# A change to a kernel

A Trainium2 kernel in raw Bass. Each change is traced through the code before it is run; then its result is given, and at the end why.

## The inputs

From the reference program:

~~~python
kernel_name = 'mk_flamingo_gated_d4_seqx_r8_903d22'
~~~

The reference program's inputs, by name, type and shape:

~~~text
x: float32 [32, 128, 128]
itok_S_0_31: int32 [128]
ctx_1024: float32 [32, 128, 128]
mask_1x1xSxS2_ik0: int32 [1, 1, 128, 128]
g_xattn: float32 [4]
g_ffn: float32 [4]
L0_ffn_phi_w: float32 [2048, 128]
L0_ffn_phi_b: float32 [2048]
L0_ffn_expert_w: float32 [64, 128, 128]
L0_ffn_expert_b: float32 [64, 128]
L1_xattn_Wq: float32 [128, 128]
L1_xattn_bq: float32 [128]
L1_xattn_Wk: float32 [128, 128]
L1_xattn_bk: float32 [128]
L1_xattn_Wv: float32 [128, 128]
L1_xattn_bv: float32 [128]
L1_xattn_Wo: float32 [128, 128]
L1_xattn_bo: float32 [128]
L1_ffn_centroids: float32 [16, 128]
L1_ffn_expert_biases: float32 [16]
L1_ffn_Wr: float32 [16, 128, 128]
L1_ffn_br: float32 [16, 128]
L1_ffn_Ws: float32 [2, 128, 128]
L1_ffn_bs: float32 [2, 128]
L2_ffn_gate_w: float32 [128, 8]
L2_ffn_w1: float32 [8, 128, 512]
L2_ffn_w2: float32 [8, 512, 128]
L3_xattn_Wq: float32 [128, 128]
L3_xattn_bq: float32 [128]
L3_xattn_Wk: float32 [128, 128]
L3_xattn_bk: float32 [128]
L3_xattn_Wv: float32 [128, 128]
L3_xattn_bv: float32 [128]
L3_xattn_Wo: float32 [128, 128]
L3_xattn_bo: float32 [128]
L3_ffn_gate_w: float32 [128, 8]
L3_ffn_gate_b: float32 [8]
L3_ffn_w1: float32 [8, 128, 512]
L3_ffn_b1: float32 [8, 512]
L3_ffn_w2: float32 [8, 512, 128]
L3_ffn_b2: float32 [8, 128]
~~~

## The kernel

This version passes the check below. Parts that the changes do not touch are left out, as marked.

~~~python
import numpy as np
from contextlib import ExitStack
import concourse.bass as bass
from concourse import mybir
F32 = mybir.dt.float32
F32R = mybir.dt.float32r
BF16 = mybir.dt.bfloat16
I32 = mybir.dt.int32
U32 = mybir.dt.uint32
ALU = mybir.AluOpType
ACT = mybir.ActivationFunctionType
AX = mybir.AxisListType
B, S, D = 32, 128, 128
GB = 4
NG = B // GB
GD = GB * D
# ... lines 17 to 19 left out
H, HD = 16, 8
# ... lines 21 to 30 left out
    def link(self, ins):
        ins.then_inc(self.sem, 1)
        self.k += 1
        self.eng.wait_ge(self.sem, self.base + self.k)
# ... lines 35 to 47 left out
class Stage:
# ... lines 49 to 57 left out
    def sb(self, name, shape, dt=F32):
        return self.ctx.enter_context(self.nc.sbuf_tensor(f"{self.name}_{name}", shape, dt))
    def bank(self, name, dt=F32):
        return self.ctx.enter_context(self.nc.psum_tensor(f"{self.name}_{name}", [128, 512], dt))
# ... lines 62 to 68 left out
        self.st, self.p = st, p
# ... lines 70 to 108 left out
        self.st, self.p = st, p
# ... lines 110 to 138 left out
    def gpsimd(self, eng, n, u):
        nc, p = self.st.nc, self.p
        eng.wait_ge(self.var_ready, n + 2)
        nc.gpsimd.tensor_tensor(p.rstd[:, bass.ds(n * GB, GB)], self.mv[:, u, :, 1], p.mhalf[:, 0:GB], ALU.pow)\
            .then_inc(self.rstd_done, 1)
def over_groups(eng, body, steps=None, per=0):
# ... lines 145 to 153 left out
def over_groups_skewed(eng, body, steps=None, per=0):
# ... lines 155 to 172 left out
def stage_a(nc, p, d):
# ... lines 174 to 176 left out
    with Stage(nc, "A") as st:
# ... lines 178 to 202 left out
        def _(sp):
            sp.dma_start(itok[:], d["itok"]).then_inc(s["tok_in"], 16)
            for g in range(NG):
                sp.dma_start(p.X[:, g * GB:(g + 1) * GB, :], d["x"][:, g * GB:(g + 1) * GB, :]).then_inc(x_in[g], 16)
                if g == 0:
                    sp.dma_start(p.ident[:], d["ident"]).then_inc(s["const_in"], 16)
# ... lines 209 to 230 left out
        def _(g):
            steps = Steps(g, s["g_step"])
            for dst, src in ((graw[:, 0:4], d["g_xattn"]), (graw[:, 4:8], d["g_ffn"])):
                g.dma_start(dst, src.rearrange("(a n) -> a n", a=1).to_broadcast([128, 4])).then_inc(s["g_in"], 16)
# ... lines 235 to 262 left out
        def _(v):
# ... lines 264 to 272 left out
            def guard(n):
                cols = slice(n * GB, (n + 1) * GB)
# ... lines 275 to 303 left out
            for n in range(NG + 2):
# ... lines 305 to 310 left out
                if n >= 2:
                    steps.need(known[n - 2])
                    steps.need(combine(n - 2))
                    cols = slice((n - 2) * GB, (n - 1) * GB)
# ... lines 315 to 367 left out
    def __init__(self, st, p, one=False):
        self.st, self.p, self.at = st, p, int(one)
# ... lines 370 to 402 left out
class SoftUnit:
    def __init__(self, st, size, probs_used, phiT, bias3, every, ring=4, delay=1, banks=2):
        self.st, self.size, self.ng, self.RING, self.delay = st, size, 512 // size, ring, delay
# ... lines 406 to 408 left out
        self.E = [st.sb(f"E{i}", [128, 512]) for i in range(self.RING)]
# ... lines 410 to 415 left out
        self.exp_done = st.sem("exp_done")
        self.sum_done = st.sem("sum_done")
# ... lines 418 to 428 left out
    def scalar_split(self, q):
        cols = slice(q * 512, (q + 1) * 512)
        self.st.nc.scalar.activation(self.hi[:, cols], self.raw[:, cols], ACT.Copy).then_inc(self.phi_hi, 1)
    def vector_split(self, eng, q):
        cols = slice(q * 512, (q + 1) * 512)
# ... lines 434 to 436 left out
    def tensor_logits(self, eng, k, x, p):
        q, bank, last = k % NQ, self.bank(k)[:], k - len(self.banks)
        nc, cols = self.st.nc, slice(q * 512, (q + 1) * 512)
        if last >= 0 and self.shifted(last):
            eng.wait_ge(self.diff_done, self.shifts(last))
        elif last >= 0:
            eng.wait_ge(self.exp_done, last + 1)
# ... lines 444 to 448 left out
        ins = nc.tensor.matmul(bank, xhi, self.lo[:, cols], start=False, stop=self.bias3 is None)
# ... lines 450 to 452 left out
    def vector(self, eng, k):
        nc, before = self.st.nc, k - self.delay
        lg = self.bank(k)[:].rearrange("p (n q) -> p n q", q=self.size)
        eng.wait_ge(self.logits_ready, k + 1)
        nc.vector.tensor_reduce(self.m[:, k % 4, :], lg, AX.X, ALU.max, negate=True).then_inc(self.max_done, 1)
        if before >= 0:
            self.vector_sum(eng, before)
        if self.shifted(k):
            eng.wait_ge(self.max_done, k + 1)
            eng.wait_ge(self.probs_used, k + 1)
            nc.vector.tensor_tensor(self.grouped(k), lg, self.m[:, k % 4, :].unsqueeze(2)
                                    .to_broadcast([128, self.ng, self.size]), ALU.add).then_inc(self.diff_done, 1)
        if before >= 0:
            self.vector_inverse(eng, before)
    def vector_sum(self, eng, k):
        eng.wait_ge(self.exp_done, k + 1)
        eng.wait_ge(self.probs_ready, k + 1)
        self.st.nc.vector.tensor_reduce(self.r[:, k % 2, :], self.grouped(k), AX.X, ALU.add).then_inc(self.sum_done, 1)
    def vector_inverse(self, eng, k):
        r = self.r[:, k % 2, :]
        eng.wait_ge(self.sum_done, k + 1)
        self.st.nc.vector.reciprocal(r, r).then_inc(self.inverse_done, 1)
    def scalar_exp(self, eng, k):
        nc, e = self.st.nc, self.E[k % self.RING]
        if self.shifted(k):
            eng.wait_ge(self.diff_done, self.shifts(k))
            nc.scalar.activation(e[:], e[:], ACT.Exp).then_inc(self.exp_done, 1)
# ... lines 480 to 482 left out
        for g in range(self.ng):
            cols = slice(g * self.size, (g + 1) * self.size)
            ins = nc.scalar.activation(e[:, cols], self.bank(k)[:, cols], ACT.Exp, bias=self.m[:, k % 4, g:g + 1])
        ins.then_inc(self.exp_done, 1)
    def gpsimd(self, eng, k):
        e = self.grouped(k)
        eng.wait_ge(self.inverse_done, k + 1)
        self.st.nc.gpsimd.tensor_tensor(e, e, self.r[:, k % 2, :].unsqueeze(2)
                                        .to_broadcast([128, self.ng, self.size]), ALU.mult).then_inc(self.probs_ready, 1)
NQ = NE_L0 // 512
UG = GB * NQ
def stage_b1(nc, p, d, XtT):
    LAG, DELAY = 5, 2
    NU = NG * UG
    FOLD = [3 * UG + 4 * q + 4 for q in range(NQ)]
    CLEAR = [5 * UG + 4 * q for q in range(NHG)]
    with Stage(nc, "B1") as st:
# ... lines 500 to 508 left out
        def _(sp):
            sp.dma_start(p.phiT[1][:], d["phiT_slots"]).then_inc(slots_in, 16)
            sp.dma_start(p.row0, d["phiT_slots"][0:1, :].to_broadcast([128, NE_L0])).then_inc(slots_in, 16)
# ... lines 512 to 520 left out
        def _(g):
            nc.gpsimd.memset(zero[:], 0.0).then_inc(consts, 1)
            credit(g, (soft.probs_ready, 2))
            for k in range(NU):
# ... lines 525 to 530 left out
                if k in FOLD:
# ... lines 532 to 535 left out
                    cols = slice(q * 512, (q + 1) * 512)
# ... lines 537 to 576 left out
        def _(t):
# ... lines 578 to 582 left out
            def dispatch(k):
                t.wait_ge(soft.probs_ready, k + 3)
                nc.tensor.matmul(acc[k % NQ][:], front.xn[k // UG % 2][:, k % UG // NQ, :], soft.E[k % soft.RING][:],
                                 start=False, stop=False, skip_group_check=True).then_inc(probs_used, 1)
            for k in range(NU):
# ... lines 588 to 590 left out
                cols = slice(w // NQ * 128, (w // NQ + 1) * 128)
# ... lines 592 to 601 left out
def stage_mid(nc, p, d, XtT, yn):
    NC = NE_L0 // 128
    HC = NC // 2
    with Stage(nc, "M") as st:
# ... lines 606 to 703 left out
        def _(t):
# ... lines 705 to 717 left out
            def experts(q):
# ... lines 719 to 721 left out
                for c in range(4 * q, 4 * q + 4):
                    cols = slice((c % 4) * 128, (c % 4 + 1) * 128)
# ... lines 724 to 736 left out
def stage_b2(nc, p, d, yn, Yt):
    LAG, DELAY = 4, 2
    NU = NG * UG
    with Stage(nc, "B2") as st:
        front, tail = FrontHalves(st, p, one=True), Tail(st, p)
# ... lines 742 to 752 left out
        def _(sp):
# ... lines 754 to 758 left out
            for r, i in enumerate((0, 1, 0)):
                for h4 in range(NHG):
                    sp.dma_start(p.KS[0][r * HW + h4 * HD:r * HW + (h4 + 1) * HD, :, h4, :].bitcast(F32),
                                 p.keys_d[i].rearrange("(g h p) k -> h p g k", g=NHG, h=NHG)[h4]).then_inc(k_in, 16)
            sp.wait_ge(k_in, 16 * 3 * NHG)
# ... lines 764 to 836 left out
        def _(t):
# ... lines 838 to 855 left out
            for k in range(NU):
# ... lines 857 to 859 left out
                cols = slice(w // NQ * 128, (w // NQ + 1) * 128)
# ... lines 861 to 873 left out
NHG = 4
HW = NHG * HD
class Route:
    R = B * S
    W = D + 1
    NT = B * TOPK * S // 128 + NX - 1
# ... lines 880 to 882 left out
        self.st, self.p, nc = st, p, st.nc
# ... lines 884 to 905 left out
    def fill(self, sp, d):
        for dst, src in ((self.tables[:], d["F3_tables"]), (self.strict[:], d["strict"]),
                         (self.rw[0:1, :], d["F3_rb"]), (self.rw[1:128, :], d["F3_rW"][1:128, :]),
                         (self.rw0[1:128, :], d["F3_rW"][0:1, :].to_broadcast([127, NX]))):
            sp.dma_start(dst, src).then_inc(self.table_in, 16)
        for e in range(NX):
            for i in range(4):
                at = e * self.R + i * 1024
                sp.dma_start(self.xs_d[at:at + 1024, :], d["F3_fill"][e * 1024:(e + 1) * 1024, :]).then_inc(self.filled, 16)
# ... lines 915 to 937 left out
    def complete(self, g, m):
        nc, u = self.st.nc, m % 2
        g.wait_ge(self.xr_ready, m + 1)
        nc.gpsimd.tensor_copy(self.XR[u][:, :, 1, 1:D], self.XR[u][:, :, 0, 1:D]).then_inc(self.xr_copied, 1)
        for c in range(TOPK):
            nc.gpsimd.tensor_copy(self.XR[u][:, :, c, D], self.ids[:, c, m * GB:(m + 1) * GB]).then_inc(self.xr_copied, 1)
# ... lines 944 to 962 left out
    def ranks(self, t, m, bank):
        nc, M = self.st.nc, self.M16[m % 2]
        t.wait_ge(self.M_ready, m + 1)
        nc.tensor.matmul(bank[:, 0:GB * NX], self.strict16[:], M[:].rearrange("p b e -> p (b e)"), start=True, stop=False,
                         skip_group_check=True)
        for j in range(GB):
            ins = nc.tensor.matmul(bank[:, (j + 1) * NX:(GB + 1) * NX].rearrange("p (b e) -> p b e", e=NX), self.ones16[:],
                                   M[:, j:j + 1, :].to_broadcast([128, GB - j, NX]), start=False, stop=(j == GB - 1),
                                   skip_group_check=True)
        return ins
    PICKS, PARTS = 13, 18
    def choose(self, m, i, bank):
        nc, u = self.st.nc, m % 2
        cols = slice(m * GB, (m + 1) * GB)
# ... lines 977 to 994 left out
        if i == 12:
            return nc.vector.tensor_tensor(self.M16[u][:], self.oh[:, 0, cols, :], self.oh[:, 1, cols, :], ALU.add)
        if i == 13:
            return nc.vector.tensor_tensor(work[:], bank[:, 0:GB * NX].rearrange("p (b e) -> p b e", e=NX),
                                           self.base[:].unsqueeze(1).to_broadcast([128, GB, NX]), ALU.add)
        if i == 14:
            return nc.vector.tensor_tensor(self.base[:], self.base[:], bank[:, GB * NX:(GB + 1) * NX], ALU.add)
        if i == 15:
            return nc.vector.tensor_tensor(picked[:], self.oh[:, :, cols, :], work[:].unsqueeze(1)
                                           .to_broadcast([128, TOPK, GB, NX]), ALU.mult)
        if i == 16:
            return nc.vector.tensor_reduce(self.place[u][:], picked[:], AX.X, ALU.add)
        return nc.vector.tensor_copy(self.slot[u][:], self.place[u][:])
def stage_attn(nc, p, d, name, gate, rope, first, route=None, keyed=False):
# ... lines 1009 to 1016 left out
    NU = NG * UG
# ... lines 1018 to 1038 left out
    with Stage(nc, name) as st:
# ... lines 1040 to 1052 left out
        mi, mneg = st.sb("mi", [128, 128], I32), st.sb("mneg", [128, 128], BF16)
        t1 = {k: st.sb(f"t1{k}", [128, GD]) for k in "qk"}
        t2 = {k: st.sb(f"t2{k}", [128, GD]) for k in "qk"} if rope else None
        hi = {k: st.sb(f"{k}hi", [128, GD], F32R) for k in "qk"}
# ... lines 1057 to 1067 stand in the diff
            xrT = st.sb("xrT", [128, GD])
            wr, wb, b1r = st.sb("wr", [128, FF]), st.sb("wb", [128, FF]), st.sb("b1r", [1, FF])
            wf = st.sb("wf", [128, FF])
        aux = [st.bank(f"aux{i}") for i in range(2)]
        sc = [st.bank(f"sc{i}") for i in range(2)]
        pt = [st.bank(f"pt{i}") for i in range(2)]
        pp = [st.bank(f"pp{i}") for i in range(2)]
# ... lines 1075 to 1081 stand in the diff
        NW, NO = 3 if rope else 2, 2
        split_d = {k: [nc.dram_tensor(f"{name}_{k}split{u}", (2, 128, GD), F32, kind="Internal").ap() for u in range(2)]
                   for k in "qk"}
        def need_bank(eng, a):
# ... lines 1086 to 1093 left out
        def q_landed(n):
            return 16 * 3 * (NHG if n % 2 == 0 else 0) + 16 * 3 * (n // 2 + n % 2)
        def diagonal(t, at):
            return bass.AP(t.tensor, at, [t.ap[0], [HW, NHG], [128 + HD, NHG], [1, HD]])
        def spread_q(eng, u):
            for r, i in enumerate((0, 0, 1)):
                eng.dma_start(QS[u][r * HW:(r + 1) * HW, :, :].bitcast(F32),
                              split_d["q"][u][i].rearrange("(g p) k -> p g k", g=NHG)).then_inc(s_qin[u], 16)
        block = st.block()
        @block.sync
        def _(sp):
# ... lines 1105 to 1107 left out
            if keyed:
                credit(sp, (s["k_put"], 32), (s_kin[0], 16 * 3 * NHG))
# ... lines 1110 to 1114 left out
            sp.dma_start(bo[:], d[f"{name}_bo"].to_broadcast([128, 128])).then_inc(s["o_in"], 16)
# ... lines 1116 to 1118 left out
            def spread(n):
                u = n % 2
                if n >= 2:
                    sp.wait_ge(s["sc_ready"], (n - 1) * UG)
                    sp.wait_ge(s_qin[u], q_landed(n - 2))
                    sp.wait_ge(s_kin[u], 16 * 3 * NHG * (n // 2))
# ... lines 1125 to 1129 left out
            def put_keys(n):
# ... lines 1131 to 1135 left out
                for r, i in enumerate((0, 1, 0)):
                    for h4 in range(NHG):
                        sp.dma_start(p.KS[u][r * HW + h4 * HD:r * HW + (h4 + 1) * HD, :, h4, :].bitcast(F32),
                                     split_d["k"][u][i].rearrange("(g h p) k -> h p g k", g=NHG, h=NHG)[h4])\
                            .then_inc(s_kin[u], 16)
            def load_weights(e):
# ... lines 1142 to 1144 left out
                sp.dma_start(wb[:], d["F3_w1"][0:1, e, :].to_broadcast([128, FF])).then_inc(s["wr_in"], 16)
# ... lines 1146 to 1149 left out
            for n in range(NG):
                if n < 2:
                    sp.wait_ge(s["zeroed"], n + 1)
# ... lines 1153 to 1165 left out
        def _(g):
            def zero(u):
                if first and u:
                    nc.gpsimd.memset(p.KS[u][:].bitcast(F32), 0.0).then_inc(s["zeroed"], 1)
                else:
                    g.sem_inc(s["zeroed"], 1)
            def split(k, n):
                if rope:
                    g.wait_ge(s[k + "_taken"], n + 1)
                    nc.gpsimd.tensor_tensor(t1[k][:], t1[k][:], t2[k][:], ALU.add).then_inc(s[k + "_sum"], 1)
                g.wait_ge(s[k + "_hi"], n + 1)
                nc.gpsimd.tensor_tensor(lo[k][:], t1[k][:], hi[k][:].bitcast(F32), ALU.subtract)\
                    .then_inc(s[k + "_split"], 1)
            def zero_rest(u):
                nc.gpsimd.memset(QS[u][3 * HW:128, :, :].bitcast(F32), 0.0).then_inc(s["QS_zeroed"], 1)
# ... lines 1181 to 1185 left out
            else:
                split("k", 0)
            split("q", 0)
            g.wait_ge(s["q_split"], 1)
            zero_rest(0)
            g.wait_ge(s["QS_zeroed"], 1)
            zero(1)
            g.wait_ge(s["zeroed"], 2)
            zero_rest(1)
            g.wait_ge(s["QS_zeroed"], 2)
            def fold(e):
                g.wait_ge(s["wr_in"], 48 * (e + 1))
                if e:
                    g.wait_ge(route.w1_put, 16 * e)
                nc.gpsimd.tensor_tensor(wf[:], wr[:], wb[:], ALU.subtract).then_inc(s["w_diff"], 1)
                g.wait_ge(s["w_diff"], e + 1)
                nc.gpsimd.tensor_copy(wf[0:1, :], b1r[:]).then_inc(s["w_folded"], 1)
            def scatter_between(m, n, w, puts):
                if not (route and 0 <= m < NG - 2):
# ... lines 1205 to 1228 stand in the diff
            tail.gpsimd(g, NG - 1, (NG - 1) % 2)
        @block.vector
        def _(v):
            steps = Steps(v, s["v_step"])
            credit(v, (tail.var_ready, 1))
            def normalise(n):
                for j in range(GB):
                    b = n * GB + j
                    ins = nc.vector.tensor_scalar(xn[n % 2][:, j, :], p.X[:, b, :], p.mean[:, b:b + 1], p.rstd[:, b:b + 1],
# ... lines 1238 to 1245 left out
            def take(use, n):
# ... lines 1247 to 1251 left out
                elif use == "v":
                    if n >= 2:
                        v.wait_ge(s["av_done"], (n - 1) * UG)
                    else:
                        v.wait_ge(s["VZ_zeroed"], n + 1)
                    for j in range(GB):
                        vz = VZ[u][:, j, :]
                        ins = nc.vector.tensor_copy(diagonal(vz, vz.offset), bank[:, j * 128:(j + 1) * 128]
                                                    .rearrange("p (t g d) -> p t g d", t=NHG, g=NHG))
                    steps.link(ins)
                    v.sem_inc(s["v_ready"], 1)
                    v.sem_inc(free(a), 1)
                else:
# ... lines 1265 to 1267 left out
                    if rope:
                        dst, table = (t2[k], "sin" + k) if use[1:] else (t1[k], "cos" + k)
                        ins = nc.vector.scalar_tensor_tensor(
                            dst[:].rearrange("p (a s) -> p a s", a=GB), bank[:].rearrange("p (a s) -> p a s", a=GB),
                            bias["b" + use][:, 0:1], tab[table][:].unsqueeze(1).to_broadcast([128, GB, S]),
                            ALU.add, ALU.mult)
                    else:
                        ins = nc.vector.tensor_scalar(t1[k][:], bank[:], bias["b" + use][:, 0:1],
                                                      HD ** -0.5 if use == "q" else 1.0, ALU.add, ALU.mult)
                    ins.then_inc(free(a), 1)
                    if use[1:] or not rope:
                        v.wait_ge(free(a), a // 2 + 1)
                        v.sem_inc(s[k + ("_taken" if rope else "_sum")], 1)
            def maximum(k):
# ... lines 1282 to 1296 stand in the diff
                v.wait_ge(s["aux_full"], a + 1)
                xg = xgroup(p, n)
                nc.vector.scalar_tensor_tensor(xg, aux[a % 2][:].rearrange("p (a d) -> p a d", a=GB),
                                               p.gate[:, gate:gate + 1], xg, ALU.mult, ALU.add).then_inc(free(a), 1)
            def add_constant(n):
# ... lines 1302 to 1304 left out
                return steps.mark(nc.vector.tensor_tensor(xg, xg, gcb[:].unsqueeze(1).to_broadcast([128, GB, D]), ALU.add))
# ... lines 1306 to 1332 left out
            def constants():
                v.wait_ge(s["o_in"], 16 * NO)
                nc.vector.tensor_scalar(mneg[:], mi[:], 0.0, NEG, ALU.is_equal, ALU.mult)
                steps.link(nc.vector.tensor_copy(bvb[:], bias["bv"][:].to_broadcast([128, 128])))
                v.sem_inc(s["const_ready"], 1)
# ... lines 1338 to 1341 left out
                steps.link(nc.vector.tensor_scalar(gcb[:], gcb[:], p.gate[:, gate:gate + 1], None, ALU.mult))
            for use in BEGIN:
                if use == "const":
# ... lines 1345 to 1352 stand in the diff
            nc.vector.memset(VZ[1][:], 0.0).then_inc(s["VZ_zeroed"], 1)
            for n in range(NG):
# ... lines 1355 to 1362 stand in the diff
                        for use in uses:
                            if TAKE[use] == w:
                                take(use, n + 1)
                    if n:
# ... lines 1367 to 1370 left out
                            mark = tail.row_stats(v, n - 1, (n - 1) % 2, steps)
                        if w == OUT_TAKE + 2:
                            steps.need(mark)
# ... lines 1374 to 1379 stand in the diff
                        mark = add_constant(n - 1)
                    if n and w == OUT_TAKE + 1:
                        steps.need(mark)
                        mark = tail.combine(v, n - 1, (n - 1) % 2, steps)
                    if n and route and w == NORMALISE:
                        v.wait_ge(tail.rstd_done, n + 2)
                        v.wait_ge(tail.var_ready, n + 1)
                        if n >= 3:
# ... lines 1388 to 1396 stand in the diff
            for w in range(UG):
                for half in range(2):
                    route_part(NG - 2, w, half)
        @block.scalar
        def _(a):
# ... lines 1402 to 1405 left out
                nc.scalar.activation(hi[k][:], t1[k][:], ACT.Copy).then_inc(s[k + "_hi"], 1)
            def exponent(k):
                e = E[k % 4]
# ... lines 1409 to 1414 stand in the diff
                ins.then_inc(s["exp_done"], 1)
            def move(k):
                a.wait_ge(s["pt_ready"], k + 1)
                if k >= 4:
                    a.wait_ge(s["av_done"], k - 3)
                nc.scalar.activation(PT[k % 4][:], pt[k % 2][:], ACT.Copy).then_inc(s["pt_moved"], 1)
# ... lines 1421 to 1437 left out
            for r, (part, done) in enumerate(((hi["q"], "q_hi"), (hi["q"], "q_hi"), (lo["q"], "q_split"))):
                a.wait_ge(s[done], 1)
                for g in range(NHG):
                    a.dma_start(QS[0][r * HW:(r + 1) * HW, g, :].bitcast(F32),
                                part[g * HW:(g + 1) * HW, :].bitcast(F32)).then_inc(s_qin[0], 16)
# ... lines 1443 to 1455 left out
            for k in range(NU - TURN, NU):
# ... lines 1457 to 1460 left out
        def _(t):
            def put(use, n):
# ... lines 1463 to 1467 left out
                if use == "x":
                    for j in range(GB):
                        ins = nc.tensor.transpose(bank[:, j * 128:(j + 1) * 128], xn[u][:, j, :], p.ident[:])
# ... lines 1471 to 1483 left out
            def output(n):
                a = turn_of["out", n]
                t.wait_ge(s["OT_ready"], (n + 1) * GB)
                need_bank(t, a)
                for j in range(GB):
                    ins = nc.tensor.matmul(aux[a % 2][:, j * 128:(j + 1) * 128], OT[n % 2][:, j * 128:(j + 1) * 128],
# ... lines 1490 to 1509 left out
            def scores(k):
                n, j, hg = k // UG, k // NHG % GB, k % NHG
                if k >= 2:
                    t.wait_ge(s["exp_done"], k - 1)
                nc.tensor.matmul(sc[k % 2][:], QS[n % 2][:, hg, j * 128:(j + 1) * 128],
                                 p.KS[n % 2][:, hg, :, j * 128:(j + 1) * 128], start=True, stop=False)
                nc.tensor.matmul(sc[k % 2][:], p.ident16[:], mneg[:].unsqueeze(1).to_broadcast([128, NHG, 128]),
                                 start=False, stop=True).then_inc(s["sc_ready"], 1)
            def turn(k):
                t.wait_ge(s["exp_done"], k + 1)
                if k >= 2:
                    t.wait_ge(s["pt_moved"], k - 1)
                for c in range(NHG):
                    ins = nc.tensor.transpose(pt[k % 2][:, c * 128:(c + 1) * 128], E[k % 4][:, c * 128:(c + 1) * 128],
                                              p.ident[:])
                ins.then_inc(s["pt_ready"], 1)
            def attend(k):
                n, j, hg = k // UG, k // NHG % GB, k % NHG
                if k % UG == 0:
                    t.wait_ge(s["v_ready"], n + 1)
                b = k // NHG
# ... lines 1531 to 1543 stand in the diff
            for use in BEGIN:
                if use == "const":
                    c = turn_of["const", 0]
                    t.wait_ge(s["const_ready"], 1)
# ... lines 1548 to 1553 left out
            for n in range(NG):
                t.wait_ge(s_qin[n % 2], q_landed(n))
                t.wait_ge(s_kin[n % 2], 16 * 3 * NHG * (n // 2 + 1))
                if n < 2:
                    t.wait_ge(s["QS_zeroed"], n + 1)
                for w in range(UG):
                    k = n * UG + w
                    scores(k)
                    if k >= TURN:
                        turn(k - TURN)
# ... lines 1564 to 1569 stand in the diff
                                put(use, n + 1)
                    if n and w == OUT_PUT:
                        output(n - 1)
# ... lines 1573 to 1576 left out
                        put_route("rows", n - 1)
            for k in range(NU, NU + ATTEND):
                if k < NU + TURN:
                    turn(k - TURN)
# ... lines 1581 to 1586 stand in the diff
            if route:
                put_route("ranks", NG - 2)
TAKEN = -3.3e38
class Router:
    STEPS = 9
    def __init__(self, st, p, name, ne, over_chosen):
        self.st, self.p, self.name, self.ne, self.over_chosen = st, p, name, ne, over_chosen
# ... lines 1594 to 1598 left out
        self.E, self.r = st.sb("rE", [128, GB, ne]), st.sb("rr", [128, GB])
# ... lines 1600 to 1606 left out
    def load(self, eng, d):
        eng.dma_start(self.W[:], d[self.name + "_rW"]).then_inc(self.in_, 16)
        eng.dma_start(self.b[:], d[self.name + "_rb"].to_broadcast([128, self.ne])).then_inc(self.in_, 16)
# ... lines 1610 to 1624 left out
    def choose(self, eng, n, steps):
# ... lines 1626 to 1628 left out
        steps.link(nc.vector.tensor_tensor(L, self.ps[:, 0:GB * ne].rearrange("p (a e) -> p a e", a=GB),
                                           self.b[:].unsqueeze(1).to_broadcast([128, GB, ne]), ALU.add))
# ... lines 1631 to 1634 left out
        nc.vector.tensor_tensor(self.E[:], L, self.top[:, :, 0:1].to_broadcast([128, GB, ne]), ALU.subtract)\
# ... lines 1636 to 1642 left out
    def weigh(self, eng, n, u, steps):
        nc, ne = self.st.nc, self.ne
        eng.wait_ge(self.exp, n + 1)
        if not self.over_chosen:
            steps.link(nc.vector.tensor_reduce(self.r[:], self.E[:], AX.X, ALU.add))
        steps.link(nc.vector.scalar_tensor_tensor(self.E[:], self.mr[:, :, 0:ne], TAKEN, self.E[:],
# ... lines 1649 to 1656 left out
    def scalar_exp(self, eng, n):
        eng.wait_ge(self.diff, n + 1)
        self.st.nc.scalar.activation(self.E[:], self.E[:], ACT.Exp).then_inc(self.exp, 1)
    def tensor_turn(self, eng, n, u):
        eng.wait_ge(self.G_ready, n + 1)
        stand(eng, self.turn_waited)
        self.st.nc.tensor.transpose(self.ps[0:GB * self.ne, 128:256], self.G[u][:].rearrange("p a e -> p (a e)"),
                                    self.p.ident[:]).then_inc(self.GT_ps, 1)
# ... lines 1665 to 1668 left out
def stage_l1_ffn(nc, p, d, route):
    NO, NA, RP, SH = NR // 4, NR - NR // 4, 6, 3
    with Stage(nc, "F1") as st:
        front, tail = Front(st, p), Tail(st, p)
# ... lines 1673 to 1683 left out
        s = {k: st.sem(k) for k in ("w_in", "blk_in", "zeroed", "v_step", "ws_ready", "e_ready", "own_used", "given_used",
# ... lines 1685 to 1687 left out
        def _(sp):
# ... lines 1689 to 1692 left out
            sp.wait_ge(s["zeroed"], 1)
# ... lines 1694 to 1697 left out
        def _(g):
            nc.gpsimd.memset(blk[:], 0.0).then_inc(s["zeroed"], 1)
# ... lines 1700 to 1713 left out
        def _(v):
# ... lines 1715 to 1721 left out
            v.wait_ge(s["zeroed"], 1)
# ... lines 1723 to 1828 left out
def stage_l2_attn(nc, p, d, xf, L):
    SCALE = float(np.sqrt(D // 16))
    with Stage(nc, "A2") as st:
        tail = Tail(st, p)
        cT, cN = st.sb("cT", [128, B, S]), st.sb("cN", [128, B, D])
        negm, sums = st.sb("negm", [128, 2, GB]), st.sb("sums", [128, 4, GB])
        xn, xnT, E, PT = ([st.sb(f"{k}{u}", [128, GD]) for u in range(2)] for k in ("xn", "xnT", "E", "PT"))
# ... lines 1836 to 1869 left out
        def _(v):
# ... lines 1871 to 1874 left out
            for t in range(NG + 4):
                scored, attended, renewed = (0 <= t - i < NG for i in (1, 3, 4))
                u1, u3, n4 = (t - 1) % 2, (t - 3) % 4, t - 4
                if scored:
                    v.wait_ge(s["sc_ready"], t)
                    top = steps.mark(nc.vector.tensor_reduce(negm[:, u1, :], sc[u1][:].rearrange("p (a k) -> p a k", a=GB),
                                                             AX.X, ALU.max, negate=True))
                if scored:
                    steps.need(top)
                    nc.vector.tensor_scalar(negm[:, u1, :], negm[:, u1, :], SCALE, None, ALU.mult).then_inc(s["max_ready"], 1)
                if attended:
                    v.wait_ge(s["exp_done"], (t - 2) * GB)
# ... lines 1887 to 1914 left out
        def _(a):
            for t in range(NG + PICK):
                if t < NG:
                    a.wait_ge(s["xnT_ps"], t + 1)
                    if t >= 2:
                        a.wait_ge(s["sc_ready"], t - 1)
                    nc.scalar.activation(xnT[t % 2][:], front[:], ACT.Copy).then_inc(s["xnT_ready"], 1)
                if 0 <= t - 2 < NG:
                    n = t - 2
                    a.wait_ge(s["pt_ready"], n + 1)
                    if n >= 2:
                        a.wait_ge(s["po_ready"], n - 1)
                    nc.scalar.activation(PT[n % 2][:], pt[n % 2][:], ACT.Copy).then_inc(s["pt_moved"], 1)
# ... lines 1928 to 1933 left out
                if 0 <= t - 1 < NG:
                    n = t - 1
                    a.wait_ge(s["max_ready"], n + 1)
                    if n >= 2:
                        a.wait_ge(s["pt_ready"], n - 1)
                    for j in range(GB):
                        nc.scalar.activation(E[n % 2][:, j * 128:(j + 1) * 128], sc[n % 2][:, j * 128:(j + 1) * 128], ACT.Exp,
                                             bias=negm[:, n % 2, j:j + 1], scale=SCALE,
                                             accum_out=sums[:, n % 4, j:j + 1]).then_inc(s["exp_done"], 1)
# ... lines 1943 to 1947 left out
        def _(t_):
            for t in range(NG + PICK):
# ... lines 1950 to 1958 left out
                if 0 <= n2 < NG:
                    t_.wait_ge(s["exp_done"], (n2 + 1) * GB)
                    if n2 >= 2:
                        t_.wait_ge(s["pt_moved"], n2 - 1)
# ... lines 1963 to 1965 left out
                    ins.then_inc(s["pt_ready"], 1)
                if 0 <= n1 < NG:
                    t_.wait_ge(s["xnT_ready"], n1 + 1)
                    t_.wait_ge(s["cT_in0"] if n1 * GB < FIRST else s["cT_in1"], 16)
                    if n1 >= 2:
                        t_.wait_ge(s["exp_done"], (n1 - 1) * GB)
# ... lines 1972 to 1974 left out
                    ins.then_inc(s["sc_ready"], 1)
# ... lines 1976 to 1982 left out
                if 0 <= n3 < NG:
                    t_.wait_ge(s["cN_in0"] if n3 * GB < FIRST else s["cN_in1"], 16)
                    t_.wait_ge(s["pt_moved"], n3 + 1)
# ... lines 1986 to 2001 left out
def stage_l2_ffn(nc, p, d, gate, route, xn, L, key):
# ... lines 2003 to 2005 left out
    RW = B * NX // 128
# ... lines 2007 to 2009 left out
    with Stage(nc, "F2") as st:
        tail = Tail(st, p)
# ... lines 2012 to 2022 left out
        PT = [st.sb(f"PT{i}", [128, S]) for i in range(RW)]
# ... lines 2024 to 2039 left out
        def _(sp):
            for dst, src in ((upper[:], d["upper"]), (iota[:], d["iota"].to_broadcast([128, 2 * SL]))):
                sp.dma_start(dst, src).then_inc(s["c_in"], 16)
            for dst, src in ((Wk[:], d[key + "_W"][:, 1, :]), (bk[:], d[key + "_b"]),
                             (rot[1][:].rearrange("p (a d) -> p a d", a=GB), d["ctxT"][:, 0:GB, :])):
                sp.dma_start(dst, src).then_inc(s["kw_in"], 16)
# ... lines 2046 to 2051 left out
            for r, i in enumerate((0, 1, 0)):
                for h4 in range(NHG):
                    sp.dma_start(p.KS[0][r * HW + h4 * HD:r * HW + (h4 + 1) * HD, :, h4, :].bitcast(F32),
                                 k_d[i].rearrange("(g h p) k -> h p g k", g=NHG, h=NHG)[h4]).then_inc(s["k_in"], 16)
            sp.wait_ge(s["k_in"], 16 * 3 * NHG)
        @block.gpsimd
        def _(g):
# ... lines 2059 to 2062 left out
            for i in range(NP2):
                g.wait_ge(s["match_ready"], NP2 + i + 1)
                mi = match[i % 2][:].rearrange("p (a c) -> p a c", c=CAP)
                nc.gpsimd.tensor_tensor(mi, mi, G[:, i * 2 * NX:(i + 1) * 2 * NX].unsqueeze(2)
                                        .to_broadcast([128, 2 * NX, CAP]), ALU.mult).then_inc(s["weighted"], 1)
# ... lines 2068 to 2071 left out
        def _(v):
# ... lines 2073 to 2106 left out
            def find(k):
# ... lines 2108 to 2112 left out
                nc.vector.tensor_tensor(match[k % 2][:].rearrange("p (a c) -> p a c", c=CAP),
                                        iota[:].rearrange("p (a c) -> p a c", c=CAP),
                                        slot[:, i * 2 * NX:(i + 1) * 2 * NX].unsqueeze(2)
                                        .to_broadcast([128, 2 * NX, CAP]), ALU.is_equal).then_inc(s["match_ready"], 1)
# ... lines 2117 to 2177 left out
        def _(t):
# ... lines 2179 to 2235 left out
            def put_back(i):
# ... lines 2237 to 2239 left out
                for j in range(2):
                    for c in range(2):
                        cols = slice((2 * j + c) * 128, (2 * j + c + 1) * 128)
# ... lines 2243 to 2261 left out
def stage_l3_ffn(nc, p, d, name, gate, out, route):
    NT, NC = route.NT, TOPK * B
    ROWS = NC * S
    RG, RY, RH, RW = 6, 4, 3, 4
    LAST = (NG - 1,)
    with Stage(nc, name) as st:
# ... lines 2268 to 2278 left out
        both = st.sb("both", [128, TOPK, B, NX])
# ... lines 2280 to 2284 left out
        rcmp, rsum, rtab = st.sb("rcmp", [1, NT, NX - 1]), st.sb("rsum", [1, NT]), st.sb("rtab", [1, NT], I32)
# ... lines 2286 to 2306 left out
        def _(sp):
# ... lines 2308 to 2310 left out
            sp.wait_ge(s["zeroed"], 1)
# ... lines 2312 to 2338 left out
        def _(g):
            nc.gpsimd.memset(blk[:], 0.0).then_inc(s["zeroed"], 1)
# ... lines 2341 to 2352 left out
        def _(v):
# ... lines 2354 to 2396 left out
            nc.vector.scalar_tensor_tensor(rtab[:], iota_t, 128.0, rsum[:], ALU.mult, ALU.add).then_inc(s["rtab_ready"], 1)
# ... lines 2398 to 2444 left out
            def total(n):
                v.wait_ge(s["part_sum"], n + 1)
                v.wait_ge(s["scaled"], n + 1)
                cols = slice(n * GB, (n + 1) * GB)
                nc.vector.tensor_tensor(xgroup(p, n), yl[0][:, cols, :], yl[1][:, cols, :], ALU.add).then_inc(s["x_new"], 1)
# ... lines 2450 to 2495 left out
        def _(t):
# ... lines 2497 to 2511 left out
            def turn_x(i):
# ... lines 2513 to 2515 left out
                nc.tensor.transpose(xb[:, 0:128], xg[i % RG][:, 0:D], p.ident[:]).then_inc(s["xT_ps"], 1)
# ... lines 2517 to 2559 left out
def stage_out(nc, p, out):
    with Stage(nc, "O") as st:
# ... lines 2562 to 2564 left out
        def _(sp):
            sp.dma_start(out, p.X[:]).then_inc(stored, 16)
# ... lines 2567 to 2569 left out
def build(nc, d, out, layers=range(1, 9)):
    ctx = ExitStack()
    with ctx:
        p = P()
        def sb(name, shape, dt=F32, at=ctx):
            return at.enter_context(nc.sbuf_tensor(name, shape, dt))
        p.X = sb("X", [128, B, D])
        p.mean, p.rstd, p.mhalf = sb("mean", [128, B]), sb("rstd", [128, B]), sb("mhalf", [128, B])
        p.gate, p.ident = sb("gate", [128, 8]), sb("ident", [128, 128])
# ... lines 2579 to 2595 left out
        route = Route(ctx.enter_context(Stage(nc, "R")), p)
# ... lines 2597 to 2687 left out
~~~

## The check

Each version is built for the chip and then run in the instruction-level simulator with its race detector on. The run must end, and the outputs must be finite and agree with the reference within bounds. A version can fail by a data race, a semaphore race, a deadlock, NaN or inf, wrong values, a read of memory that it has not written, or a refusal by the build. The simulator fills memory that was never written with NaN and refuses most reads of bytes that still belong to an earlier tile.

## Change 1, to the kernel above

~~~diff
--- before.py
+++ after.py
@@ -1057,11 +1057,13 @@
         lo = {k: st.sb(f"{k}lo", [128, GD], F32R) for k in "qk"}
         QS = [st.sb(f"QS{u}", [128, NHG, GD], F32R) for u in range(2)]
         VZ = [st.sb(f"VZ{u}", [128, GB, NHG * 128]) for u in range(2)]
-        OZ = st.sb("OZ", [128, NHG * 128])
+        fold1, fold2 = st.sb("fold1", [128, NHG, 64]), st.sb("fold2", [128, NHG, 32])
+        fold3 = [st.sb(f"fold3{i}", [128, NHG, 16]) for i in range(2)]
+        rsum = [st.sb(f"rsum{i}", [128, NHG, NHG]) for i in range(2)]
         negm = st.sb("negm", [128, 4, NHG])
         E = [st.sb(f"E{i}", [128, 512]) for i in range(4)]
         PT = [st.sb(f"PT{i}", [128, 512]) for i in range(4)]
-        rinv = [st.sb(f"rinv{i}", [128, 128]) for i in range(2)]
+        rinv = [st.sb(f"rinv{i}", [128, NHG * NHG]) for i in range(2)]
         OT = [st.sb(f"OT{u}", [128, GD]) for u in range(2)]
         tail = Tail(st, p)
         if route:
@@ -1075,7 +1077,7 @@
         s = {k: st.sem(k) for k in (
             "w_in", "o_in", "c_in0", "c_in1", "v_step", "xn_ready", "aux_full", "aux_free0", "aux_free1",
             "q_split", "k_split", "q_put", "k_put", "q_taken", "k_taken", "q_sum", "k_sum", "q_hi", "k_hi",
-            "sc_ready", "max_ready", "exp_done", "pt_ready", "pt_moved", "av_done", "inv_done", "OT_ready", "v_ready", "const_ready", "zeroed", "VZ_zeroed", "QS_zeroed",
+            "sc_ready", "max_ready", "exp_done", "pt_ready", "pt_moved", "av_done", "inv_done", "half1", "half2", "folded", "sum_done", "spread_done", "OT_ready", "v_ready", "const_ready", "zeroed", "VZ_zeroed", "QS_zeroed",
             "wr_in", "w_folded", "w_diff")}
         s_qin = [st.sem(f"q_in{u}") for u in range(2)]
         s_kin = [st.sem(f"k_in{u}") for u in range(2)]
@@ -1205,24 +1207,44 @@
                     return
                 g.wait_ge(s["av_done"], min(n * UG + w - ATTEND + 1, NU))
                 route.scatter(g, m, puts)
+            def halve(k):
+                e, i = E[k % 4][:].rearrange("p (h k) -> p h k", h=NHG), k // 2
+                g.wait_ge(s["exp_done"], k + 1)
+                nc.gpsimd.tensor_tensor(fold1[:], e[:, :, 0:64], e[:, :, 64:128], ALU.add).then_inc(s["half1"], 1)
+                g.wait_ge(s["half1"], i + 1)
+                nc.gpsimd.tensor_tensor(fold2[:], fold1[:, :, 0:32], fold1[:, :, 32:64], ALU.add).then_inc(s["half2"], 1)
+                g.wait_ge(s["half2"], i + 1)
+                if i >= 2:
+                    g.wait_ge(s["sum_done"], k - 3)
+                nc.gpsimd.tensor_tensor(fold3[i % 2][:], fold2[:, :, 0:16], fold2[:, :, 16:32], ALU.add)\
+                    .then_inc(s["folded"], 1)
             credit(g, (tail.rstd_done, 2))
             if route:
                 route.prepare(g)
             for n in range(NG):
-                scatter_between(n - 3, n, 1, range(2, 5))
-                if n + 1 < NG:
-                    split("k", n + 1)
-                scatter_between(n - 3, n, 3, range(5, 7))
-                if route and n >= 2:
-                    route.complete(g, n - 2)
-                if route:
-                    fold(n)
-                if n + 1 < NG:
-                    split("q", n + 1)
-                scatter_between(n - 3, n, 9, range(7, 8))
-                if n:
-                    tail.gpsimd(g, n - 1, (n - 1) % 2)
-                scatter_between(n - 2, n, UG - 1, range(2))
+                for w in range(UG):
+                    if w % 2 == 0:
+                        halve(n * UG + w)
+                    if w == 1:
+                        scatter_between(n - 3, n, 1, range(2, 4))
+                    if w == 2 and n + 1 < NG:
+                        split("k", n + 1)
+                    if w == 3:
+                        scatter_between(n - 3, n, 3, range(4, 6))
+                        if route and n >= 2 and n < 3:
+                            route.complete(g, n - 2)
+                    if w == 5:
+                        scatter_between(n - 3, n, 5, range(6, 8))
+                        if route and n >= 3:
+                            route.complete(g, n - 2)
+                        if route:
+                            fold(n)
+                    if w == 6 and n + 1 < NG:
+                        split("q", n + 1)
+                    if w == 14 and n:
+                        tail.gpsimd(g, n - 1, (n - 1) % 2)
+                    if w == 15:
+                        scatter_between(n - 2, n, UG - 1, range(2))
             if route:
                 scatter_between(NG - 3, NG, UG, range(2, route.PUTS))
                 route.complete(g, NG - 2)
@@ -1282,15 +1304,29 @@
                 v.wait_ge(s["sc_ready"], k + 1)
                 nc.vector.tensor_reduce(negm[:, k % 4, :], sc[k % 2][:].rearrange("p (h k) -> p h k", h=NHG),
                                         AX.X, ALU.max, negate=True).then_inc(s["max_ready"], 1)
+            def add_up(k):
+                b, hg = divmod(k, NHG)
+                if k % 2:
+                    v.wait_ge(s["exp_done"], k + 1)
+                    src = E[k % 4][:].rearrange("p (h k) -> p h k", h=NHG)
+                else:
+                    v.wait_ge(s["folded"], k // 2 + 1)
+                    src = fold3[k // 2 % 2][:]
+                if hg == 0 and b >= 2:
+                    v.wait_ge(s["inv_done"], b - 1)
+                nc.vector.tensor_reduce(rsum[b % 2][:, :, hg], src, AX.X, ALU.add).then_inc(s["sum_done"], 1)
             def invert(b):
-                v.wait_ge(s["av_done"], NHG * (b + 1))
-                nc.vector.reciprocal(rinv[b % 2][:], pp[b % 2][:, 128:256]).then_inc(s["inv_done"], 1)
+                v.wait_ge(s["sum_done"], NHG * (b + 1))
+                if b >= 2:
+                    v.wait_ge(s["spread_done"], b - 1)
+                nc.vector.reciprocal(rinv[b % 2][:], rsum[b % 2][:].rearrange("p c h -> p (c h)")).then_inc(s["inv_done"], 1)
             def divide(b):
                 n, cols = b // GB, slice((b % GB) * 128, (b % GB + 1) * 128)
                 if b % GB == 0 and n >= 2:
                     v.wait_ge(s["aux_full"], turn_of["out", n - 2] + 1)
-                v.wait_ge(s["inv_done"], b + 1)
-                nc.vector.tensor_tensor(OT[n % 2][:, cols], pp[b % 2][:, 0:128], rinv[b % 2][:], ALU.mult)\
+                v.wait_ge(s["spread_done"], b + 1)
+                v.wait_ge(s["av_done"], NHG * (b + 1))
+                nc.vector.tensor_tensor(OT[n % 2][:, cols], pp[b % 2][:, 0:128], pp[b % 2][:, 128:256], ALU.mult)\
                     .then_inc(s["OT_ready"], 1)
             def add_output(n):
                 a = turn_of["out", n]
@@ -1345,8 +1381,6 @@
                     constants()
                     continue
                 if use == "v":
-                    steps.link(nc.vector.memset(OZ[:], 0.0))
-                    steps.link(nc.vector.memset(diagonal(OZ[:], OZ[:].offset), 1.0))
                     nc.vector.memset(VZ[0][:], 0.0).then_inc(s["VZ_zeroed"], 1)
                 if not (keyed and use == "x"):
                     take(use, 0)
@@ -1355,8 +1389,8 @@
                 for w in range(UG):
                     k = n * UG + w
                     b, due = (k - DIVIDE) // NHG, k >= DIVIDE and k % NHG == 0
-                    if due:
-                        invert(b)
+                    if k >= 6 and (k - 6) % NHG == 0:
+                        invert((k - 6) // NHG)
                     if n + 1 < NG:
                         if w == 0:
                             normalise(n + 1)
@@ -1374,6 +1408,8 @@
                             tail.hand_over(v, n - 1, (n - 1) % 2)
                     route_part(n - 2, w, 0)
                     maximum(k)
+                    if k >= 2:
+                        add_up(k - 2)
                     if due:
                         divide(b)
                     if n and w == OUT_TAKE:
@@ -1388,9 +1424,11 @@
                             v.wait_ge(s["aux_full"], turn_of["rows", n - 3] + 1)
                         route.normalise(v, n - 1)
                     route_part(n - 2, w, 1)
-            for b in range(B - 2, B):
-                invert(b)
-                divide(b)
+            divide(B - 2)
+            add_up(NU - 2)
+            add_up(NU - 1)
+            invert(B - 1)
+            divide(B - 1)
             add_output(NG - 1)
             steps.need(add_constant(NG - 1))
             tail.vector(v, NG - 1, (NG - 1) % 2, steps, None)
@@ -1409,6 +1447,7 @@
                 a.wait_ge(s["max_ready"], k + 1)
                 if k >= 4:
                     a.wait_ge(s["pt_ready"], k - 3)
+                    a.wait_ge(s["sum_done"], k - 3)
                 for h in range(NHG):
                     ins = nc.scalar.activation(e[:, h * 128:(h + 1) * 128], sc[k % 2][:, h * 128:(h + 1) * 128],
                                                ACT.Exp, bias=negm[:, k % 4, h:h + 1])
@@ -1531,13 +1570,16 @@
                 if hg == 0 and b >= 2:
                     t.wait_ge(s["OT_ready"], b - 1)
                 t.wait_ge(s["pt_moved"], k + 1)
-                for at, weights in ((0, VZ[n % 2][:, j, :]), (128, OZ[:])):
-                    for c in range(NHG):
-                        ins = nc.tensor.matmul(pp[b % 2][c * HW:(c + 1) * HW, at:at + 128],
-                                               weights[:, hg * 128 + c * HW:hg * 128 + (c + 1) * HW],
-                                               PT[k % 4][:, c * 128:(c + 1) * 128], start=(hg == 0 and at == 0),
-                                               stop=(hg == NHG - 1), skip_group_check=True)
+                for c in range(NHG):
+                    ins = nc.tensor.matmul(pp[b % 2][c * HW:(c + 1) * HW, 0:128],
+                                           VZ[n % 2][:, j, hg * 128 + c * HW:hg * 128 + (c + 1) * HW],
+                                           PT[k % 4][:, c * 128:(c + 1) * 128], start=(hg == 0),
+                                           stop=(hg == NHG - 1), skip_group_check=True)
                 ins.then_inc(s["av_done"], 1)
+            def spread_sums(b):
+                t.wait_ge(s["inv_done"], b + 1)
+                nc.tensor.matmul(pp[b % 2][:, 128:256], rinv[b % 2][:].unsqueeze(2).to_broadcast([128, NHG * NHG, HD]),
+                                 p.ident[:], start=True, stop=True, skip_group_check=True).then_inc(s["spread_done"], 1)
             if keyed:
                 put("x", 0)
             t.wait_ge(s["w_in"], 16 * NW)
@@ -1564,6 +1606,8 @@
                     if k > ATTEND and k % 2:
                         attend(k - ATTEND - 1)
                         attend(k - ATTEND)
+                    if k >= 7 and k % NHG == 3:
+                        spread_sums(k // NHG - 1)
                     if n + 1 < NG:
                         for use in uses:
                             if PUT[use] == w:
@@ -1581,6 +1625,8 @@
                 if k % 2:
                     attend(k - ATTEND - 1)
                     attend(k - ATTEND)
+                if k % NHG == 3:
+                    spread_sums(k // NHG - 1)
             if route:
                 put_route("logits", NG - 2)
             output(NG - 1)
~~~

### Trace

1. The hunks, in order.
   - Buffers: `OZ` goes. `fold1`, `fold2`, `fold3[2]` and `rsum[2]` come. `rinv` shrinks from 128 to 16 columns.
   - Semaphores: `half1`, `half2`, `folded`, `sum_done`, `spread_done`.
   - GpSimd: `halve(k)` for even k. The group loop is paced by w, and scatter, split, complete, fold and tail move into slots.
   - Vector: `add_up` is new. `invert` reads `rsum`. `divide` takes both inputs from `pp[b % 2]`.
   - Vector: the `OZ` memsets go, `invert` moves to k = 4b+6, `add_up(k - 2)` follows `maximum(k)`, and the ending is rewritten.
   - Scalar: `exponent` gains a wait on `sum_done`.
   - Tensor: `attend` keeps only the VZ half. `spread_sums` writes `pp[b % 2][:, 128:256]`, called at k % 4 == 3.

2. Space. Removed: 2048 (OZ) + 1024 (rinv) = 3072 bytes per partition. Added: 1024 + 512 + 512 + 128 + 128 = 2304. The total shrinks. No printed line still uses `OZ`.

3. Constants. NU = 8·16 = 128 = 4·B. The old loop left blocks 30 and 31 for the end, and its last due step is k=124, so DIVIDE = 8. Attends run in pairs at odd k, and the ending must reach `attend(127)` at k = 127+ATTEND, so ATTEND is even. Its value is in omitted lines. The final `spread_sums(31)` needs k=131, so ATTEND is at least 4; 4 is used below.

4. Does the spread clear an open accumulation? At k=5 `attend(0)` and `attend(1)` are issued, at k=7 `attend(2)` and `attend(3)`, then `spread_sums(0)`. Its `start=True` clears bits over bank `pp[0]` but not data, as the Trainium skill's PSUM page says, and block 0 has finished accumulating. Block 2 opens later with its own start. Block 30 spreads at k=127 and block 31 at k=131, after `attend(127)`. With ATTEND = 4 nothing is lost.

5. Is the layout right? `add_up` writes `rsum[b % 2][:, :, hg]`, indexed (c, hg), flattened to c·4+hg. The stationary operand repeats each column HD=8 times, so output row m holds rinv column m//8. The VZ diagonal puts data at row c·32 + hg·8 + d, whose m//8 is 4c+hg. The rows agree, and the identity as moving operand turns queries into columns. The stationary pattern is [128,16,8] with a zero step; its product is 128 columns. Whether the builder takes a three-dimensional stationary operand is not shown.

6. `fold1`, `fold2` ordering on GpSimd. RAW is covered by waits on `half1` and `half2`. The next write of `fold1` follows the wait `half2 >= i + 1`. The write of `fold2` in trip i+1 follows the read by trip i's third instruction, and nothing on GpSimd waits on `folded`. Could it overlap? The wait `half1 >= i + 2` is met only by a GpSimd instruction issued after that read, and the Trainium skill gives each Q7 core its own 16 partitions, working its shares of the instructions one after another, with identical partitions here. That closes it for the bytes concerned, since an instruction completes only when all cores have.

7. `fold3` and `E` reuse. For k=4, i=2, `sum_done >= 1` means `add_up(0)` has read `fold3[0]`. For exp(4), `sum_done >= 1` means `add_up(0)`, which waited `folded >= 1`, so `halve(0)` is finished with `E[0]`. For odd k=5, `sum_done >= 2` covers the direct read by `add_up(1)`. Closed for both parities.

8. `rsum` and `rinv` reuse. `invert(b)` runs at k=4b+6, when add_ups through 4b+3 have been issued; its wait is 4(b+1). Block b+2's first `add_up` waits `inv_done >= b + 1`. `rinv[b % 2]` is rewritten after `spread_done >= b - 1`. For b=2 that is 1, the spread of block 0.

9. Core-loop deadlock. At vector step k, `maximum(k)` needs scores(k), which needs exp(k-2), which needs `sum_done >= k - 5`. The vector has already issued k-2 sums. `add_up(k-2)` then needs exp(k-2) or `halve(k-2)`. `divide(0)` at k=8 needs `spread_done >= 1` from tensor step 7, which needs `inv_done >= 1` from vector step 6. At the end, `divide(30)` needs tensor step 127, whose scores need exp(125), already fed. Then come `add_up(126)`, `add_up(127)`, `invert(31)` and `divide(31)` against the spread at 131. No cycle.

10. The GpSimd slots. Scatter at w=15 needs `av_done` 16n+12, made at tensor step 16n+15, while the next halve is needed at vector step 16n+18. `split("k", n + 1)` sits before `halve(16n+4)`, which vector step 16n+6 needs, so the take of k must come by then. `route.normalise` waits `rstd_done >= n + 2`, produced at w=14, so NORMALISE must be at least 14. The TAKE and NORMALISE values are left out, so neither place is decided. Puts 2..7 and 0..1 are still each covered once.

11. `divide` operands. The old line read `pp[b % 2][:, 0:128]` and `rinv[b % 2][:]`, one PSUM and one SBUF input. The new line is `nc.vector.tensor_tensor(OT[n % 2][:, cols], pp[b % 2][:, 0:128], pp[b % 2][:, 128:256], ALU.mult)`. `pp` comes from `st.bank`, that is `psum_tensor`. Both tensor inputs are therefore in PSUM. Is that legal? The Trainium skill's PSUM page allows a VectorE instruction at most one tensor input from PSUM; with two, the chip reads the second as zeros without an error. The exemption for pointer scalars does not apply, since 128:256 is a full [128,128] tensor. The exempt pairs are MATCH_VALUE_LOAD forms, not this.

12. Do other added lines break it? `add_up` reads SBUF `E` or `fold3`; `invert` reads SBUF `rsum`; `halve` has both inputs in SBUF and none in PSUM. Only `divide` does. It is emitted for all 32 blocks of every `stage_attn` call.

13. Bank conflicts in `pp`. `divide(b)` waits for both `spread_done >= b + 1` and `av_done >= NHG * (b + 1)`. The next writer, `attend(4(b+2))`, waits `OT_ready >= b + 1`. Ordered both ways.

14. Weighing. The synchronisation traced is complete apart from hidden slot constants. The certain fault is the multiply with two PSUM tensor inputs, which breaks a hardware operand rule and is met when the instruction is built or verified, before any run. If no build check holds the rule, a simulator that follows the chip would multiply by zeros and give wrong values; one that does not model it would pass. The forecast is a refusal by the build.

Verdict before the run: the build refuses it (chance of passing: 20 in 100).

### Result

The version was refused by the build.

~~~text
AssertionError: tensor_tensor: in0 and in1 cannot both be in PSUM; an instruction reads at most one non-scalar input from PSUM (copy one to SBUF first)
  line 2645, in build: stage_attn(nc, p, d, "L1", 1, True, True, None, True)
  line 1252, in stage_attn: @block.vector
  line 1414, in _: divide(b)
  line 1329, in divide: nc.vector.tensor_tensor(OT[n % 2][:, cols], pp[b % 2][:, 0:128], pp[b % 2][:, 128:256], ALU.mult)\
~~~

## Trying a fix

Step 11 found it: the message's line 1329 is its `divide` multiply, with `in0` = `pp[b % 2][:, 0:128]` and `in1` = `pp[b % 2][:, 128:256]`. The repair copies the spread inverse into the `OT` columns first, links, then multiplies in place.

~~~diff
--- before.py
+++ after.py
@@ -1327,5 +1327,6 @@
                 v.wait_ge(s["spread_done"], b + 1)
                 v.wait_ge(s["av_done"], NHG * (b + 1))
-                nc.vector.tensor_tensor(OT[n % 2][:, cols], pp[b % 2][:, 0:128], pp[b % 2][:, 128:256], ALU.mult)\
+                steps.link(nc.vector.tensor_copy(OT[n % 2][:, cols], pp[b % 2][:, 128:256]))
+                nc.vector.tensor_tensor(OT[n % 2][:, cols], pp[b % 2][:, 0:128], OT[n % 2][:, cols], ALU.mult)\
                     .then_inc(s["OT_ready"], 1)
             def add_output(n):
~~~

Each Vector instruction now has at most one PSUM tensor input. The `aux_full` wait precedes the copy, readers wait on `OT_ready` after the multiply, and no buffer or semaphore is added. `v_step` gains 32 counts per stage, which `steps.link` tracks. The Tensor block may still refuse the three-dimensional stationary operand of `spread_sums`, and the left-out slot constants could hide a deadlock. A pass is somewhat likelier than not. Chance of passing: 66 in 100.

The patched version was refused by the build.

~~~text
AssertionError: matmul: the stationary operand (lhsT) lowers to [[16, 128], [1, 16], [0, 8]], which must be a [K, M] pattern with exactly one free dimension (got 3 dims including the partition dim); slice or rearrange lhsT so its free dims merge (the compiler back end: "RHS AP can only have one free dimension")
  line 2646, in build: stage_attn(nc, p, d, "L1", 1, True, True, None, True)
  line 1500, in stage_attn: @block.tensor
  line 1611, in _: spread_sums(k // NHG - 1)
  line 1582, in spread_sums: nc.tensor.matmul(pp[b % 2][:, 128:256], rinv[b % 2][:].unsqueeze(2).to_broadcast([128, NHG * NHG, HD]),
~~~

### A second try, on top of the first

The first cause was right: the two-PSUM refusal is gone and the Vector block now builds. A fault it hid shows in the Tensor block. Line 1582, added by the change in `spread_sums`, passes `rinv[b % 2][:].unsqueeze(2).to_broadcast([128, NHG * NHG, HD])` as stationary operand. It lowers to [[16, 128], [1, 16], [0, 8]], two free dimensions where one is allowed, and a step of 1 followed by a step of 0 cannot merge. Step 5 left this open. The 128 columns must stand in SBUF, so `invert` can broadcast `rsum` while taking the reciprocal. Two wide buffers would raise the added space to 3200 bytes against 3072 removed; one gives 2688, with `invert(b)` waiting for the spread of block b-1. The stationary slices in `attend` have one free dimension.

~~~diff
--- before.py
+++ after.py
@@ -1064,5 +1064,5 @@
         E = [st.sb(f"E{i}", [128, 512]) for i in range(4)]
         PT = [st.sb(f"PT{i}", [128, 512]) for i in range(4)]
-        rinv = [st.sb(f"rinv{i}", [128, NHG * NHG]) for i in range(2)]
+        rinv = st.sb("rinv", [128, 128])
         OT = [st.sb(f"OT{u}", [128, GD]) for u in range(2)]
         tail = Tail(st, p)
@@ -1318,7 +1318,9 @@
             def invert(b):
                 v.wait_ge(s["sum_done"], NHG * (b + 1))
-                if b >= 2:
-                    v.wait_ge(s["spread_done"], b - 1)
-                nc.vector.reciprocal(rinv[b % 2][:], rsum[b % 2][:].rearrange("p c h -> p (c h)")).then_inc(s["inv_done"], 1)
+                if b:
+                    v.wait_ge(s["spread_done"], b)
+                nc.vector.reciprocal(rinv[:].rearrange("p (m d) -> p m d", d=HD),
+                                     rsum[b % 2][:].rearrange("p c h -> p (c h)").unsqueeze(2)
+                                     .to_broadcast([128, NHG * NHG, HD])).then_inc(s["inv_done"], 1)
             def divide(b):
                 n, cols = b // GB, slice((b % GB) * 128, (b % GB + 1) * 128)
@@ -1580,6 +1582,6 @@
             def spread_sums(b):
                 t.wait_ge(s["inv_done"], b + 1)
-                nc.tensor.matmul(pp[b % 2][:, 128:256], rinv[b % 2][:].unsqueeze(2).to_broadcast([128, NHG * NHG, HD]),
-                                 p.ident[:], start=True, stop=True, skip_group_check=True).then_inc(s["spread_done"], 1)
+                nc.tensor.matmul(pp[b % 2][:, 128:256], rinv[:], p.ident[:], start=True, stop=True,
+                                 skip_group_check=True).then_inc(s["spread_done"], 1)
             if keyed:
                 put("x", 0)
~~~

The stationary operand becomes a plain 128 by 128 tile with the same column order. The single buffer is rewritten only after its reader: spread b-1 falls at tensor step 4b+3, which vector step 4b+6 has already fed, so the new wait closes no cycle. Space stays below the original. The remaining risks are the left-out slot constants, the reordered GpSimd work and a race report on the reuse of `fold2`. Chance of passing: 70 in 100.

The patched version passed the check.

The last run confirms that the patched version builds and passes the check; it was not run on a chip. The patch cures both faults and keeps the change. With a single `rinv`, `invert(b)` waits for the spread of block b-1 instead of b-2. That gives up no overlap: `divide(b - 1)`, which comes earlier in the Vector block, has already waited for `spread_done >= b`. The `steps.link` copy adds a wait in `divide`.

## Why change 1 failed

An instruction reads at most one non-scalar input from PSUM: the message gives the rule. Before the change the reciprocal had already brought the sums into SBUF as `rinv`, which kept one input of `divide` out of PSUM.

The second fault has its own rule, from the second message: a stationary operand is a [K, M] pattern with exactly one free dimension. The removed `OZ` slices were plain column ranges, so they met it.

On a chip. The build refuses this version, so no program exists and nothing reaches a chip.

The trace in hindsight. The forecast was right. Step 11 decided it, and step 12 correctly found no other added vector or GpSimd instruction with two PSUM inputs.

Step 3 does not follow where it says "so DIVIDE = 8". A last due step at k=124 serving block 29 needs (124 - DIVIDE) // 4 = 29, which 5, 6, 7 and 8 all satisfy. The first due step is k=8 in each case, so step 9's `divide(0)` at k=8 stands.

Steps 4, 9 and 10 rest on the guess ATTEND = 4, and step 10 leaves the TAKE and NORMALISE places open. The patched version passes with those values unchanged, so none of them breaks it under the check.

The first result settles step 14's hedge: the builder holds the rule. Step 5's doubt about the broadcast stationary operand was justified. The first result could not settle it, since that assertion comes in the vector block, ahead of the tensor block; the second run refused the operand.

To carry over. When a change gives an instruction a new input from PSUM, look up where each of its tensor inputs was allocated, and check that at most one non-scalar input is in PSUM. When it adds or reshapes a stationary operand, by a broadcast for example, check that the free dimensions merge into one.
